# A change to a kernel

A Trainium2 kernel in Tile for eight cores. Each change is traced through the code before it is run; then its result is given, and at the end why.

## The inputs

From the reference program:

~~~python
kernel_name = 'mk_hybrid_d1_jaxref_r8_a6402f'
~~~

The reference program's inputs, by name, type and shape, before any split over the cores:

~~~text
L0_attn_a_x: bfloat16 [16, 512, 128]
L0_attn_a_w_in: bfloat16 [384, 128]
L0_attn_a_b_in: bfloat16 [384]
L0_attn_a_w_out: bfloat16 [128, 128]
L0_attn_a_b_out: bfloat16 [128]
L0_attn_b_Wqkv: bfloat16 [384, 128]
L0_attn_b_Wo: bfloat16 [128, 128]
L0_attn_b_log_xi: bfloat16 [16]
L0_attn_b_pi_gate_logit: bfloat16 [16]
L0_attn_b_e_gate_logit: bfloat16 [16]
L0_ffn_gate_w: bfloat16 [16, 128]
L0_ffn_Wg: bfloat16 [16, 256, 128]
L0_ffn_Wu: bfloat16 [16, 256, 128]
L0_ffn_Wd: bfloat16 [16, 128, 256]
L0_ffn_Ws_g: bfloat16 [256, 128]
L0_ffn_Ws_u: bfloat16 [256, 128]
L0_ffn_Ws_d: bfloat16 [128, 256]
~~~

## The kernel

This version passes the check below.

~~~python
import math
import numpy as np
import concourse.bass as bass
import concourse.tile as tile
from concourse import mybir
F32 = mybir.dt.float32
BF = mybir.dt.bfloat16
HF = mybir.dt.float16
I32 = mybir.dt.int32
AF = mybir.ActivationFunctionType
OP = mybir.AluOpType
AX = mybir.AxisListType
NB = 2
H = 16
RS8 = 1.0 / math.sqrt(8.0)
NEG = -30000.0
BOUND = 60.0
MAGIC = 12582912.0
def input_shard_spec():
    return {"L0_attn_a_x": (("core_a", "core_b", "hbm"), None, None)}
def _consts():
    p = np.arange(128)
    ident = np.eye(128, dtype=np.float32)
    tri = (p[:, None] <= p[None, :]).astype(np.float32)
    ones = np.ones((128, 128), np.float32)
    mk = np.where(p[:, None] > p[None, :], NEG, 0.0).astype(np.float32)
    q64 = np.arange(64)
    mka = np.where((p[:, None] % 64) > q64[None, :], NEG, 0.0)
    mqa = np.where(q64[None, :] > (p[:, None] % 64), NEG, 0.0)
    iota1 = np.broadcast_to((np.arange(64) + 1.0)[None, :], (128, 64))
    ind = np.zeros((128, 512), np.float32)
    ind[0, 0::4] = 1.0
    cb = np.concatenate([ident, tri, ones, mk, mk.T, mka, mqa, iota1, ind], axis=1)
    tok = (np.arange(4)[None, :] * 128 + p[:, None]).astype(np.float32)
    kfrac = np.arange(0, 8, 2, dtype=np.float32) / np.float32(8)
    invf = (np.float32(math.pi) ** (np.float32(1.0) - kfrac)).astype(np.float32)
    th1 = (tok[:, :, None] * invf[None, None, :]).astype(np.float32)
    posc = tok - 256.0
    cf = np.concatenate([ident, th1.reshape(128, 16), posc, np.full((128, 4), -0.5, np.float32), ones], axis=1)
    return cb.astype(np.float16), cf.astype(np.float32)
def kernel(tc, ins, outs):
    nc = tc.nc
    V, A, G, T, S = nc.vector, nc.scalar, nc.gpsimd, nc.tensor, nc.sync
    out = outs[0]
    cb_np, cf_np = _consts()
    cb_d = nc.inline_tensor(cb_np, name="cbf")
    cf_d = nc.inline_tensor(cf_np, name="cfp")
    from contextlib import ExitStack
    es = ExitStack()
    with es:
        cp = es.enter_context(tc.tile_pool(name="cp", bufs=1))
        wp = es.enter_context(tc.tile_pool(name="wp", bufs=2))
        pp = es.enter_context(tc.tile_pool(name="pp", bufs=2, space=bass.MemoryType.PSUM))
        turn = {"n": 0, "alone": False}
        def wtag():
            turn["n"] ^= 1
            return "W1" if turn["alone"] or turn["n"] else "W0"
        def PW(bank=None):
            return pp.tile([128, 512], F32, name="pw", tag=wtag() if bank is None else f"W{bank}", bufs=1)
        def PWB(bank=None):
            return pp.tile([128, 1024], HF, name="pwb", tag=wtag() if bank is None else f"W{bank}", bufs=1)
        def PSB():
            return pp.tile([128, 2048], HF, name="psb", tag="S", bufs=3)
        def both(g0, g1, lead):
            for _ in range(lead):
                next(g0)
                yield
            live = [g0, g1]
            while live:
                for g in list(live):
                    try:
                        next(g)
                        yield
                    except StopIteration:
                        live.remove(g)
        def PS2():
            return pp.tile([128, 2, 512], F32, name="ps2", tag="S", bufs=3)
        def after(inst, dep):
            cls = mybir.DependencyClass.NoSync if inst.ins.engine == dep.ins.engine else mybir.DependencyClass.Sync
            tc.add_manual_dep(inst.ins, dep.ins.name, mybir.DependencyInfo(cls, mybir.DependencyReason.DATA),
                              reason="order")
            return inst
        mark = {}
        PX = ins["L0_attn_a_x"]
        xs_all = cp.tile([128, NB, 128], BF, name="xs")
        S.dma_start(out=xs_all[:], in_=PX[:, :, :].rearrange("b (p r) d -> p b r d", r=4)[:, :, 0, :])
        xs = [xs_all[:, b:b + 1, :] for b in range(NB)]
        winT = cp.tile([128, 1, 384], BF, name="winT")
        S.dma_start_transpose(out=winT[:], in_=ins["L0_attn_a_w_in"][:, :])
        xsT = cp.tile([128, 1, NB * 128], BF, name="xsT")
        S.dma_start_transpose(out=xsT[:], in_=PX[:, :, :].rearrange("b (p r) d -> (b p) r d", r=4)[:, 0, :])
        cf = cp.tile([128, cf_np.shape[1]], F32, name="cf")
        S.dma_start(out=cf[:], in_=cf_d[:, :])
        binb = cp.tile([128, 384], BF, name="binb")
        S.dma_start(out=binb[:], in_=ins["L0_attn_a_b_in"][:].unsqueeze(0).to_broadcast([128, 384]))
        cb = cp.tile([128, cb_np.shape[1]], HF, name="cb")
        S.dma_start(out=cb[:], in_=cb_d[:, :])
        gv = cp.tile([128, 3, 16], BF, name="gv")
        for i, nm in enumerate(["L0_attn_b_pi_gate_logit", "L0_attn_b_e_gate_logit", "L0_attn_b_log_xi"]):
            S.dma_start(out=gv[:, i, :], in_=ins[nm][:].unsqueeze(0).to_broadcast([128, 16]))
        woaT = cp.tile([128, 1, 128], BF, name="woaT")
        S.dma_start_transpose(out=woaT[:], in_=ins["L0_attn_a_w_out"][:, :])
        bout = cp.tile([1, 128], BF, name="bout")
        S.dma_start(out=bout[:], in_=ins["L0_attn_a_b_out"][:].unsqueeze(0))
        xb_all = cp.tile([128, NB, 4, 128], BF, name="xb")
        S.dma_start(out=xb_all[:], in_=PX[:, :, :].rearrange("b (j p) d -> p b j d", p=128))
        xb = [xb_all[:, b] for b in range(NB)]
        gwT = cp.tile([128, 1, 16], BF, name="gwT")
        S.dma_start_transpose(out=gwT[:], in_=ins["L0_ffn_gate_w"][:, :])
        wqkvT = cp.tile([128, 1, 384], BF, name="wqkvT")
        S.dma_start_transpose(out=wqkvT[:], in_=ins["L0_attn_b_Wqkv"][:, :])
        wobT = cp.tile([128, 1, 128], BF, name="wobT")
        S.dma_start_transpose(out=wobT[:], in_=ins["L0_attn_b_Wo"][:, :])
        wsg = cp.tile([128, 1, 256], BF, name="wsg")
        S.dma_start_transpose(out=wsg[:], in_=ins["L0_ffn_Ws_g"][:, :])
        wsu = cp.tile([128, 1, 256], BF, name="wsu")
        S.dma_start_transpose(out=wsu[:], in_=ins["L0_ffn_Ws_u"][:, :])
        wsd = cp.tile([128, 2, 128], BF, name="wsd")
        S.dma_start_transpose(out=wsd[:], in_=ins["L0_ffn_Ws_d"][:, :])
        wgT = cp.tile([128, 1, 4096], BF, name="wgT")
        S.dma_start_transpose(out=wgT[:], in_=ins["L0_ffn_Wg"][:, :, :].rearrange("e f d -> (e f) d"))
        wuT = cp.tile([128, 1, 4096], BF, name="wuT")
        S.dma_start_transpose(out=wuT[:], in_=ins["L0_ffn_Wu"][:, :, :].rearrange("e f d -> (e f) d"))
        wdT = cp.tile([128, 2, 2048], BF, name="wdT")
        S.dma_start_transpose(out=wdT[:], in_=ins["L0_ffn_Wd"][:, :, :].rearrange("e d f -> (e d) f"))
        o = 0
        def take(w):
            nonlocal o
            r = cb[:, o:o + w]
            o += w
            return r
        ident = take(128)
        tri = take(128)
        ones = take(128)
        mk_kq = take(128)
        mk_qk = take(128)
        mka = take(64)
        mqa = take(64)
        iota1 = take(64).rearrange("p (s t) -> p s t", t=2).unsqueeze(1).to_broadcast([128, 16, 32, 2])
        ind = take(512)
        identf = cf[:, 0:128]
        th1 = cf[:, 128:144].rearrange("p (j f) -> p j f", f=4)
        posc = cf[:, 144:148]
        mhalf = cp.tile([128, 4], F32, name="mhalf")
        G.memset(mhalf[:], -0.5)
        onesf = cf[:, 152:280]
        zeros = cp.tile([1, 288], HF, name="zeros")
        G.memset(zeros[:], 0.0)
        QK, VA = [], []
        for b in range(NB):
            t = cp.tile([128, 4, 2, 16, 32], HF, name=f"QK{b}")
            QK.append(t)
            v = cp.tile([128, 4, 16, 9], HF, name=f"VA{b}")
            VA.append(v)
        onesb = cp.tile([128, 128], BF, name="onesb")
        V.memset(onesb[:], 1.0)
        pws = PW()
        T.matmul(pws[:, 0:384], onesb[:], winT[:, 0, :], start=True, stop=True)
        wsum = cp.tile([128, 384], F32, name="wsum")
        A.copy(wsum[:], pws[:, 0:384])
        def ln_stats(x):
            st = wp.tile([128, 4, 6], F32, name="st")
            mv = wp.tile([128, 4, 2], F32, name="mv")
            for j in range(4):
                V.bn_stats(st[:, j, :], x[:, j, :])
            for j in range(4):
                V.bn_aggr(mv[:, j, :], st[:, j, :])
            ve = wp.tile([128, 4], F32, name="ve")
            V.tensor_scalar(ve[:], mv[:, :, 1], 1e-5, None, op0=OP.add)
            rs = wp.tile([128, 4], F32, name="rs")
            G.tensor_tensor(rs[:], ve[:], mhalf[:], op=OP.pow)
            return mv, rs
        def ln_apply(x, mv, rs, dst, act=(), dep=None):
            if act:
                nm = wp.tile([128, 4], F32, name="lnm")
                V.scalar_tensor_tensor(nm[:], mv[:, :, 0], -1.0, rs[:], op0=OP.mult, op1=OP.mult)
            for j in range(4):
                if j in act:
                    A.activation(out=dst[:, j, :], in_=x[:, j, :], func=AF.Identity, scale=rs[:, j:j + 1],
                                 bias=nm[:, j:j + 1])
                else:
                    inst = V.tensor_scalar(dst[:, j, :], x[:, j, :], mv[:, j, 0:1], rs[:, j:j + 1],
                                           op0=OP.subtract, op1=OP.mult)
                    if dep is not None:
                        after(inst, dep)
        xbb = {}
        def row_stats(x):
            st = wp.tile([128, 6], F32, name="sta")
            V.bn_stats(st[:], x[:, 0, :])
            mv = wp.tile([128, 2], F32, name="mva")
            V.bn_aggr(mv[:], st[:])
            ve = wp.tile([128, 1], F32, name="vea")
            V.tensor_scalar(ve[:], mv[:, 1:2], 1e-5, None, op0=OP.add)
            rs = wp.tile([128, 1], F32, name="rsa")
            G.tensor_tensor(rs[:], ve[:], mhalf[:, 0:1], op=OP.pow)
            nmean = wp.tile([128, 1], F32, name="nma")
            V.tensor_scalar(nmean[:], mv[:, 0:1], -1.0, None, op0=OP.mult)
            return nmean, rs
        def attn_a(b):
            pq = PW()
            T.matmul(pq[:, 0:384], xsT[:, 0, 128 * b:128 * b + 128], winT[:, 0, :], start=True, stop=True)
            nmean, rs = row_stats(xs[b])
            yield
            qkv = wp.tile([128, 48, 8], F32, name="qkva")
            qkvf = qkv[:].rearrange("p h d -> p (h d)")
            V.scalar_tensor_tensor(qkvf, wsum[:], nmean[:], pq[:, 0:384], op0=OP.mult, op1=OP.add)
            V.scalar_tensor_tensor(qkvf, qkvf, rs[:], binb[:], op0=OP.mult, op1=OP.add)
            qk = wp.tile([128, 32, 32], HF, name="qka")
            V.memset(qk[:].rearrange("p h r -> p (h r)"), 0.0)
            G.memset(qk[:, 16:32, 24:25], 1.0)
            V.tensor_copy(qk[:, :, 0:8], qkv[:, 0:32, :])
            V.tensor_tensor(qk[:, 0:16, 8:16], qkv[:, 0:16, :], qk[:, 0:16, 0:8], op=OP.subtract)
            V.tensor_tensor(qk[:, 16:32, 16:24], qkv[:, 16:32, :], qk[:, 16:32, 0:8], op=OP.subtract)
            G.tensor_copy(qk[:, 0:16, 16:24], qk[:, 0:16, 0:8])
            G.tensor_copy(qk[:, 16:32, 8:16], qk[:, 16:32, 0:8])
            va = wp.tile([128, 16, 17], HF, name="vaa")
            G.memset(va[:, :, 16:17], 1.0)
            V.tensor_copy(va[:, :, 0:8], qkv[:, 32:48, :])
            V.tensor_tensor(va[:, :, 8:16], qkv[:, 32:48, :], va[:, :, 0:8], op=OP.subtract)
            yield
            ptq = PWB()
            for g in range(8):
                T.transpose(ptq[:, 128 * g:128 * g + 128], qk[:, 4 * g:4 * g + 4, :], ident)
            qkT = wp.tile([128, 8, 128], HF, name="qkaT")
            mark["qkT"] = V.tensor_copy(qkT[:], ptq[:].rearrange("p (a b) -> p a b", b=128))
            def QT(h, sg_):
                return qkT[32 * (h % 4):32 * (h % 4) + 24, h // 4, 64 * sg_:64 * sg_ + 64]
            def KT(h, sg_):
                return qkT[32 * (h % 4):32 * (h % 4) + 24, 4 + h // 4, 64 * sg_:64 * sg_ + 64]
            mx = wp.tile([128, 4, 4], F32, name="mxa")
            for t2 in range(2):
                yield
                s1 = PS2()
                s1v = s1[:, :, 0:256].rearrange("p a (g k) -> p a g k", k=64)
                for g in range(4):
                    for a in range(2):
                        h = 4 * g + 2 * t2 + a
                        for sg_ in range(2):
                            T.matmul(s1v[64 * sg_:64 * sg_ + 64, a, g, :], QT(h, sg_), KT(h, sg_), start=(g == 0),
                                     stop=False, skip_group_check=True)
                for a in range(2):
                    T.matmul(s1v[:, a], ident, mqa.unsqueeze(1).to_broadcast([128, 4, 64]), start=False, stop=True,
                             skip_group_check=True)
                V.tensor_reduce(out=mx[:, 2 * t2:2 * t2 + 2, :], in_=s1v, axis=AX.X, op=OP.max)
            V.tensor_scalar(qk[:, 0:16, 24].rearrange("p (g a) -> p a g", a=4), mx[:], -1.0, None, op0=OP.mult)
            yield
            ptq2 = PWB()
            for g in range(4):
                T.transpose(ptq2[:, 128 * g:128 * g + 128], qk[:, 4 * g:4 * g + 4, :], ident)
            qT2 = wp.tile([128, 4, 128], HF, name="qaT2")
            V.tensor_copy(qT2[:], ptq2[:, 0:512].rearrange("p (a b) -> p a b", b=128))
            pT = wp.tile([128, 4, 4, 64], HF, name="pTa")
            for t2 in range(2):
                yield
                s2 = PS2()
                s2v = s2[:, :, 0:256].rearrange("p a (g k) -> p a g k", k=64)
                for g in range(4):
                    for a in range(2):
                        r0 = 32 * (2 * t2 + a)
                        for sg_ in range(2):
                            sl = slice(64 * sg_, 64 * sg_ + 64)
                            T.matmul(s2v[sl, a, g, :], qkT[r0:r0 + 25, 4 + g, sl], qT2[r0:r0 + 25, g, sl],
                                     start=(g == 0), stop=False, skip_group_check=True)
                for a in range(2):
                    T.matmul(s2v[:, a], ident, mka.unsqueeze(1).to_broadcast([128, 4, 64]), start=False, stop=True,
                             skip_group_check=True)
                mark["pTa"] = A.activation(out=pT[:, 2 * t2:2 * t2 + 2], in_=s2v, func=AF.Exp, scale=RS8)
            yield
            po = PW()
            pov = po[:, 0:272].rearrange("p (h d) -> p h d", d=17)
            for h in range(H):
                for sg_ in range(2):
                    sl = slice(64 * sg_, 64 * sg_ + 64)
                    T.matmul(pov[sl, h, :], pT[sl, h % 4, h // 4, :], va[sl, h, :], start=True, stop=True,
                             skip_group_check=True)
            rc = wp.tile([128, 16], F32, name="rca")
            mark["pv"] = V.reciprocal(rc[:], pov[:, :, 16])
            ol = wp.tile([128, 16, 8], F32, name="ola")
            V.tensor_copy(ol[:], pov[:, :, 8:16])
            on = wp.tile([128, 16, 8], F32, name="ona")
            V.tensor_tensor(on[:], pov[:, :, 0:8], ol[:], op=OP.add)
            V.tensor_tensor(on[:], on[:], rc[:].unsqueeze(2).to_broadcast([128, 16, 8]), op=OP.mult)
            if b == 0:
                pbo = PW()
                after(T.matmul(pbo[:, 0:128], ind[0:1, 0:128], bout[:], start=True, stop=True), mark["pTa"])
                bo = cp.tile([128, 128], F32, name="bo")
                A.copy(bo[:], pbo[:, 0:128])
                for i in range(NB):
                    xbb[i] = wp.tile([128, 4, 128], F32, name="xbb", tag=f"xf0_{i}", bufs=1)
                    G.tensor_tensor(xbb[i][:], xb[i], bo[:].unsqueeze(1).to_broadcast([128, 4, 128]), op=OP.add)
            yield
            pot = PW()
            T.transpose(pot[:, 0:128], on[:].rearrange("p h d -> p (h d)"), identf)
            oT = wp.tile([128, 2, 128, 4], HF, name="oTa")
            V.memset(oT[:].rearrange("p a s r -> p (a s r)"), 0.0)
            V.tensor_copy(oT[:, 0, :, 0], pot[:, 0:128])
            V.tensor_tensor(oT[:, 1, :, 0], pot[:, 0:128], oT[:, 0, :, 0], op=OP.subtract)
            oTf = oT[:].rearrange("p a s r -> p a (s r)")
            pr = PW()
            for j in range(4):
                js = slice(128 * j, 128 * j + 128)
                T.matmul(pr[:, js], oTf[:, 0, js], woaT[:, 0, :], start=True, stop=False)
                T.matmul(pr[:, js], oTf[:, 1, js], woaT[:, 0, :], start=False, stop=True)
            y = wp.tile([128, 4, 128], F32, name="x1", tag=f"x1_{b}", bufs=1)
            V.tensor_tensor(y[:], pr[:].rearrange("p (j d) -> p j d", d=128), xbb[b][:], op=OP.add)
            x1[b] = y
        def head_tiles():
            hd = {"sc": wp.tile([128, 2, 4, 16], F32, name="sc", bufs=1),
                  "scb": wp.tile([128, 2, 4, 16], HF, name="scb", bufs=1)}
            for b in range(NB):
                hd["hb", b] = wp.tile([128, 4, 128], HF, name="hb")
                hd["hT", b] = wp.tile([128, 512], HF, name="hT")
            return hd
        def head(b, x, hd, busy=False):
            pt = PW()
            for j in range(4):
                T.transpose(pt[:, 128 * j:128 * j + 128], x[:, j, :], identf)
            xT32 = wp.tile([128, 512], F32, name="xT32", tag="qka")
            (V.tensor_copy if busy else A.copy)(xT32[:], pt[:])
            mv, rs = ln_stats(x)
            yield "stats"
            ln_apply(x, mv, rs, hd["hb", b], act=(2, 3))
            pl = PW()
            lg = pl[:, 0:64].rearrange("p (j e) -> p j e", e=16)
            for j in range(4):
                T.matmul(lg[:, j, :], xT32[:, 128 * j:128 * j + 128], gwc[:], start=True, stop=True,
                         skip_group_check=True)
            yield
            mx = wp.tile([128, 4], F32, name="mxg")
            V.tensor_reduce(out=mx[:], in_=lg, axis=AX.X, op=OP.max)
            lm = wp.tile([128, 4, 16], F32, name="lm")
            V.tensor_tensor(lm[:], lg, mx[:].unsqueeze(2).to_broadcast([128, 4, 16]), op=OP.subtract)
            V.tensor_tensor(lm[:], lm[:], rs[:, 0:4].unsqueeze(2).to_broadcast([128, 4, 16]), op=OP.mult)
            ex = wp.tile([128, 4, 16], F32, name="ex")
            hd["exi"] = A.activation(out=ex[:], in_=lm[:], func=AF.Exp)
            yield "sums"
            sm = wp.tile([128, 4], F32, name="smg")
            V.tensor_reduce(out=sm[:], in_=ex[:], axis=AX.X, op=OP.add)
            rc = wp.tile([128, 4], F32, name="rcg")
            V.reciprocal(rc[:], sm[:])
            sl = slice(2 * b, 2 * b + 2)
            V.tensor_tensor(hd["sc"][:, :, sl, :], ex[:].rearrange("p (q r) e -> p r q e", r=2),
                            rc[:].rearrange("p (q r) -> p r q", r=2).unsqueeze(3).to_broadcast([128, 2, 2, 16]),
                            op=OP.mult)
            mark["soft"] = G.tensor_copy(hd["scb"][:, :, sl, :], hd["sc"][:, :, sl, :])
            pth = PWB()
            for j in range(4):
                T.transpose(pth[:, 128 * j:128 * j + 128], hd["hb", b][:, j, :], ident)
            V.tensor_copy(hd["hT", b][:], pth[:, 0:512])
        def ffn(xin, li, hd, ys=None):
            x16, hs, xg, wsl, selT, sel, eo = [{} for _ in range(7)]
            hT = [hd["hT", b] for b in range(NB)]
            hb = [hd["hb", b] for b in range(NB)]
            sc, scb, exi = hd["sc"], hd["scb"], hd["exi"]
            if li == 1:
                for b in range(NB):
                    x16[b] = wp.tile([128, 4, 128], HF, name="x16")
                    after(G.tensor_copy(x16[b][:], xin[b][:]), mark["soft"])
            ps = PW()
            for par in range(2):
                sct = T.transpose(ps[0:64, 128 * par:128 * par + 128], sc[:, par].rearrange("p a e -> p (a e)"), identf)
            scT = wp.tile([64, 256], F32, name="scT", bufs=1)
            V.tensor_copy(scT[:], ps[0:64, 0:256])
            top = wp.tile([64, 64], F32, name="top", bufs=1)
            wk = wp.tile([64, 256], F32, name="wk", bufs=1)
            def shared(b, f):
                gu = PS2()
                after(T.matmul(gu[:, 0, :], wsg[:, 0, 128 * f:128 * f + 128], hT[b][:], start=True, stop=True), sct)
                T.matmul(gu[:, 1, :], wsu[:, 0, 128 * f:128 * f + 128], hT[b][:], start=True, stop=True)
                gl = wp.tile([128, 2, 512], HF, name="gls", tag="oTa")
                after(A.activation(out=gl[:, 0, :], in_=gu[:, 0, :], func=AF.Gelu), exi)
                A.copy(gl[:, 1, :], gu[:, 1, :])
                if f == 0:
                    hs[b] = wp.tile([128, 2, 512], HF, name="hs")
                G.tensor_tensor(hs[b][:, f, :], gl[:, 0, :], gl[:, 1, :], op=OP.mult)
            cur = scT
            for r in range(8):
                V.max(top[:, 8 * r:8 * r + 8], cur[:])
                if r < 7:
                    V.match_replace(wk[:], top[:, 8 * r:8 * r + 8], cur[:], -1e30)
                    cur = wk
                if r % 2 == 0:
                    shared(r // 4, (r // 2) % 2)
                yield
            tsw = wp.tile([64, 64], F32, name="tsw", bufs=1)
            V.stream_shuffle(tsw[:], top[:], [(i + 16) % 32 for i in range(32)])
            tm = wp.tile([64, 64], F32, name="tm", bufs=1)
            V.tensor_tensor(tm[:], top[:], tsw[:, ::-1], op=OP.max)
            thr = wp.tile([64, 1], F32, name="thr")
            V.tensor_reduce(out=thr[:], in_=tm[:], axis=AX.X, op=OP.min)
            msk = wp.tile([64, 256], HF, name="msk", bufs=1)
            V.tensor_scalar(msk[:], scT[:], thr[:], None, op0=OP.is_ge)
            yield
            pm = PWB()
            for par in range(2):
                T.transpose(pm[:, 64 * par:64 * par + 64], msk[:, 128 * par:128 * par + 128], ident[0:64, 0:64])
            mt = wp.tile([128, 4, 2, 16], HF, name="mt")
            V.tensor_copy(mt[:].rearrange("p q r e -> p r q e"),
                          pm[:, 0:128].rearrange("p (r q e) -> p r q e", r=2, e=16))
            mtv = mt[:].rearrange("p (b a) r e -> p b (a r) e", b=2)
            pc = PW()
            pos = pc[:, 0:128].rearrange("p (b j e) -> p b j e", b=2, e=16)
            for i in range(3):
                T.matmul(pos[:, :, i + 1:4, :], ones, mtv[:, :, i:i + 1, :].to_broadcast([128, 2, 3 - i, 16]),
                         start=(i == 0), stop=False, skip_group_check=True)
            T.matmul(pc[:, 0:128], tri, mt[:].rearrange("p q r e -> p (q r e)"), start=False, stop=True,
                     skip_group_check=True)
            pmk = wp.tile([128, 8, 16, 2], HF, name="pmk", bufs=1)
            V.tensor_tensor(pmk[:], pc[:, 0:128].rearrange("p (j e) -> p j e", e=16).unsqueeze(3)
                            .to_broadcast([128, 8, 16, 2]),
                            mt[:].rearrange("p q r e -> p (q r) e").unsqueeze(3).to_broadcast([128, 8, 16, 2]),
                            op=OP.mult)
            yield
            po2 = {0: None, 1: None}
            if li == 1:
                pot = PS2()
                for b in range(NB):
                    po2[b] = pot[:, b, :]
                    open_out(po2[b], li, x16[b], hs[b])
            for b in range(NB):
                sel[b] = wp.tile([128, 4, 16, 64], HF, name="sel")
                selT[b] = wp.tile([128, 8, 512], HF, name="selT")
                for j in range(4):
                    V.tensor_tensor(sel[b][:, j].rearrange("p e (s t) -> p e s t", t=2), iota1,
                                      pmk[:, 4 * b + j].unsqueeze(2).to_broadcast([128, 16, 32, 2]), op=OP.is_equal)
                    S.dma_start_transpose(out=selT[b][:, :, 128 * j:128 * j + 128],
                                          in_=sel[b][:, j].rearrange("p e s -> p (e s)"))
                    yield
            mark["selT"] = selT
            def gather(b):
                sf = sel[b][:].rearrange("p j e s -> p j (e s)")
                xg[b] = wp.tile([128, 16, 64], HF, name="xg")
                pg2 = PS2()
                for n in range(2):
                    pg = pg2[:, n, :]
                    for j in range(4):
                        T.matmul(pg, hb[b][:, j, :], sf[:, j, 512 * n:512 * n + 512], start=(j == 0), stop=(j == 3))
                    A.copy(xg[b][:, 8 * n:8 * n + 8, :].rearrange("p e s -> p (e s)"), pg)
                    yield
                pwt = PW()
                wv = pwt[:, 0:16].rearrange("p (q e) -> p q e", e=2)
                for q in range(8):
                    for j in range(4):
                        T.matmul(wv[:, q, :], sf[:, j, 128 * q:128 * q + 128],
                                 scb[:, j % 2, 2 * b + j // 2, 2 * q:2 * q + 2], start=(j == 0), stop=(j == 3),
                                 skip_group_check=True)
                wsl[b] = wp.tile([128, 8], F32, name="wsl")
                V.tensor_copy(wsl[b][0:64, :], wv[0:64, :, 0])
                V.tensor_copy(wsl[b][64:128, :], wv[64:128, :, 1])
                yield
                yield from ffn_back(b, xin[b], li, None if ys is None else ys[b], po2[b], hs[b], xg[b], wsl[b], selT[b])
            yield from both(gather(0), gather(1), 6 if li == 1 else 5)
        def tk(li, j):
            return slice(128 * j, 128 * j + 128) if li == 0 else slice(j, 512, 4)
        def open_out(po, li, x16, hs):
            for j in range(4):
                js = slice(128 * j, 128 * j + 128)
                if li == 1:
                    for jj in range(4):
                        T.matmul(po[32 * jj:32 * jj + 32, js], ident[:, j:128:4], x16[:, jj, :],
                                 start=(j == 0), stop=False, skip_group_check=True)
                for f in range(2):
                    T.matmul(po[:, js], hs[:, f, tk(li, j)], wsd[:, f, :],
                             start=(f == 0 and j == 0 and li == 0), stop=False, skip_group_check=True)
        def ffn_back(b, x, li, y, po, hs, xg, wsl, selT):
            eo = wp.tile([128, 8, 128], HF, name="eo")
            def scatter(po, qs):
                for q in qs:
                    for j in range(4):
                        T.matmul(po[:, 128 * j:128 * j + 128], selT[:, q, tk(li, j)], eo[:, q, :], start=False,
                                 stop=(q == 7), skip_group_check=True)
            for e4 in range(4):
                yield
                gu = PS2()
                g4 = gu[:, 0, :].rearrange("p (e f s) -> p e f s", f=2, s=64)
                u4 = gu[:, 1, :].rearrange("p (e f s) -> p e f s", f=2, s=64)
                for ee in range(4):
                    e = 4 * e4 + ee
                    for f in range(2):
                        c0 = e * 256 + f * 128
                        T.matmul(g4[:, ee, f, :], wgT[:, 0, c0:c0 + 128], xg[:, e, :], start=True, stop=True,
                                 skip_group_check=True)
                        T.matmul(u4[:, ee, f, :], wuT[:, 0, c0:c0 + 128], xg[:, e, :], start=True, stop=True,
                                 skip_group_check=True)
                if e4 == 3:
                    if po is None:
                        po = PS2()[:, 0, :]
                        open_out(po, li, None, hs)
                    scatter(po, range(0, 4))
                gl = wp.tile([128, 512], HF, name="gle")
                A.activation(out=gl[:], in_=gu[:, 0, :], func=AF.Gelu)
                he = wp.tile([128, 4, 2, 64], HF, name="he")
                V.tensor_tensor(he[:].rearrange("p e f s -> p (e f s)"), gl[:], gu[:, 1, :], op=OP.mult)
                pe_ = PW()
                for ee in range(4):
                    e = 4 * e4 + ee
                    sl = slice(64 * (ee % 2), 64 * (ee % 2) + 64)
                    for f in range(2):
                        T.matmul(pe_[sl, 128 * (ee // 2):128 * (ee // 2) + 128], he[:, ee, f, :],
                                 wdT[:, f, 128 * e:128 * e + 128], start=(f == 0), stop=(f == 1),
                                 skip_group_check=True)
                V.tensor_tensor(eo[:, 2 * e4:2 * e4 + 2, :], pe_[:, 0:256].rearrange("p (q d) -> p q d", d=128),
                                wsl[:, 2 * e4:2 * e4 + 2].unsqueeze(2).to_broadcast([128, 2, 128]), op=OP.mult)
            yield
            scatter(po, range(4, 8))
            if li == 0:
                y = wp.tile([128, 4, 128], F32, name="xf", tag=f"xf{li}_{b}", bufs=1)
                V.tensor_tensor(y[:], po.rearrange("p (j d) -> p j d", d=128), x[:], op=OP.add)
                x2[b] = y
            else:
                yf = y[:].rearrange("p j d -> p (j d)")
                V.tensor_copy(yf[:, 0:256], po[:, 0:256])
                A.copy(yf[:, 256:512], po[:, 256:512])
        def make_qT(b, qT, c):
            ptb = PSB()
            t = wp.tile([128, 4, 512], HF, name="qkT", tag=f"qkT{c}")
            for g in range(4):
                for j in range(4):
                    T.transpose(ptb[:, 512 * g + 128 * j:512 * g + 128 * j + 128],
                                QK[b][:, j, c, 4 * g:4 * g + 4, :], ident)
                qT[c, g] = t[:, g, :]
            tf = t[:].rearrange("p c t -> p (c t)")
            V.tensor_copy(tf[:, 0:1024], ptb[:, 0:1024])
            mark["qT", b, c] = (A.copy if b == 0 and c == 1 else V.tensor_copy)(tf[:, 1024:2048], ptb[:, 1024:2048])
        def load_exp(dep):
            after(A.activation(out=dump[:], in_=onesf[0:1, 0:1], func=AF.Exp), dep)
        def attn_b(b, x):
            xn = wp.tile([128, 4, 128], HF, name="xnb", tag="hb")
            mv, rs = ln_stats(x)
            ln_apply(x, mv, rs, xn, act=(2, 3) if b == 0 else (), dep=mark["q12"] if b == 1 else None)
            pt = PWB(b)
            for j in range(4):
                T.transpose(pt[:, 128 * j:128 * j + 128], xn[:, j, :], ident)
            yield
            xnT = wp.tile([128, 512], HF, name="xnbT")
            V.tensor_copy(xnT[:], pt[:, 0:512])
            qk, va = QK[b], VA[b]
            n2 = wp.tile([128, 2, 4, 16], F32, name="n2")
            for c in (1, 0, 2):
                pq = PW(b)
                for j in range(4):
                    T.matmul(pq[:, 128 * j:128 * j + 128], xnT[:, 128 * j:128 * j + 128],
                             wqkvT[:, 0, 128 * c:128 * c + 128], start=True, stop=True)
                if c == 2:
                    vc = (A.copy if b == 0 else V.tensor_copy)(va[:, :, :, 0:8], pq[:].rearrange("p (j h d) -> p j h d", j=4, d=8))
                    if b == 0:
                        load_exp(vc)
                    continue
                qs = wp.tile([128, 512], HF, name="qs")
                first = A.copy(qs[:], pq[:])
                if b == 1:
                    after(first, mark["qT", 0, 0])
                sq = wp.tile([128, 64, 8], BF, name="sq")
                sqf = sq[:].rearrange("p h d -> p (h d)")
                if b == 0:
                    A.activation(out=sqf, in_=pq[:], func=AF.Square)
                else:
                    G.tensor_tensor(sqf, qs[:], qs[:], op=OP.mult)
                t1 = wp.tile([128, 4, 64, 2], HF, name="t1")
                V.tensor_tensor(t1[:].rearrange("p j g t -> p (j g t)"), qs[:], tcos[:].rearrange("p g t -> p (g t)"),
                                op=OP.mult)
                t2 = wp.tile([128, 4, 64, 2], HF, name="t2")
                V.tensor_tensor(t2[:, :, :, ::-1].rearrange("p j g t -> p (j g) t"),
                                qs[:].rearrange("p (g t) -> p g t", t=2), tsin[:], op=OP.mult)
                V.tensor_tensor(qk[:, :, c, :, 0:8], t1[:].rearrange("p j (h f) t -> p j h (f t)", h=16),
                                t2[:].rearrange("p j (h f) t -> p j h (f t)", h=16), op=OP.add)
                V.tensor_reduce(out=n2[:, c].rearrange("p j h -> p (j h)"), in_=sq[:], axis=AX.X, op=OP.add)
                if c == 1:
                    n1 = wp.tile([128, 16], F32, name="n1")
                    V.tensor_reduce(out=n1[:], in_=n2[:, 1].rearrange("p j h -> p h j"), axis=AX.X, op=OP.max)
                    ppn = PS2()
                    pn, pf = ppn[:, 0, :], ppn[:, 1, :]
                    T.transpose(pn[0:16, 0:128], n1[:], identf)
                    km = wp.tile([16, 1], F32, name="km")
                    V.tensor_reduce(out=km[:], in_=pn[0:16, 0:128], axis=AX.X, op=OP.max)
                    dg = wp.tile([16, 16], F32, name="dg")
                    V.tensor_scalar(dg[:], identf[0:16, 0:16], km[:], None, op0=OP.mult)
                    T.matmul(pf[:, 0:16], onesf[0:16, :], dg[:], start=True, stop=True)
                yield
            yield
            qT = {}
            make_qT(b, qT, 1)
            qk2 = wp.tile([128, 4, 16], F32, name="qk2")
            V.tensor_tensor(qk2[:], n2[:, 0], pf[:, 0:16].unsqueeze(1).to_broadcast([128, 4, 16]), op=OP.mult)
            bd = BOUND * math.sqrt(8.0)
            V.tensor_scalar(qk2[:], qk2[:], -0.5 / bd, 0.5 * bd, op0=OP.mult, op1=OP.add)
            V.scalar_tensor_tensor(qk2[:], qk2[:], 0.0, esh[:].unsqueeze(1).to_broadcast([128, 4, 16]),
                                   op0=OP.min, op1=OP.add)
            mark["q12"] = V.tensor_scalar(qk[:, :, 0, :, 12], qk2[:], -60000.0, None, op0=OP.max)
            yield
            make_qT(b, qT, 0)
            yield "qT"
            on = wp.tile([128, 4, 16, 8], HF, name="onb")
            rmin = wp.tile([128, 2], F32, name="rmin")
            for hf in range(2):
                po = pp.tile([128, 4, 8, 9], F32, name="po", tag="W0", bufs=1)
                T.matmul(po[:], zeros[0:1, 0:128], zeros[0:1, 0:288], start=True, stop=False, skip_group_check=True)
                for hp in range(4):
                    for kbs in ((0,), (1,), (2, 3)):
                        yield
                        ps = PS2()
                        offs = {}
                        n = 0
                        for kb in kbs:
                            offs[kb] = n
                            n += 512 - 128 * kb
                        for kb in kbs:
                            c0 = offs[kb]
                            w = 512 - 128 * kb
                            for i in range(2):
                                h = 8 * hf + 2 * hp + i
                                r0 = 32 * (h % 4)
                                T.matmul(ps[:, i, c0:c0 + w], qT[1, h // 4][r0:r0 + 32, 128 * kb:128 * kb + 128],
                                         qT[0, h // 4][r0:r0 + 32, 128 * kb:512], start=True, stop=True,
                                         skip_group_check=True)
                        pT = wp.tile([128, 2, 512], BF, name="pTb", bufs=4)
                        A.activation(out=pT[:, :, 0:n], in_=ps[:, :, 0:n], func=AF.Exp, scale=RS8)
                        if len(kbs) == 1:
                            dg_ = pT[:, :, 0:128]
                            V.tensor_tensor(dg_, dg_, trib[:].unsqueeze(1).to_broadcast([128, 2, 128]), op=OP.mult)
                        else:
                            dg_ = pT[:].rearrange("p i (a c) -> p i a c", a=2)[:, :, :, 0:128]
                            V.tensor_tensor(dg_, dg_, trib[:].unsqueeze(1).unsqueeze(1)
                                            .to_broadcast([128, 2, 2, 128]), op=OP.mult)
                        for i in range(2):
                            h = 8 * hf + 2 * hp + i
                            for kb in kbs:
                                for qb in range(kb, 4):
                                    c0 = offs[kb] + 128 * (qb - kb)
                                    T.matmul(po[:, qb, h % 8, :], pT[:, i, c0:c0 + 128], va[:, kb, h, :],
                                             start=False, stop=(kb == qb), skip_group_check=True)
                V.tensor_reduce(out=rmin[:, hf:hf + 1], in_=po[:, :, :, 8], axis=AX.XY, op=OP.min)
                rc = wp.tile([128, 4, 8], F32, name="rcb")
                V.reciprocal(rc[:], po[:, :, :, 8])
                for j in range(4):
                    V.tensor_tensor(on[:, j, 8 * hf:8 * hf + 8, :], po[:, j, :, 0:8],
                                    rc[:, j, :].unsqueeze(2).to_broadcast([128, 8, 8]), op=OP.mult)
            yield
            V.tensor_scalar(bad[:, 2 * b:2 * b + 2], rmin[:], 1e-27, None, op0=OP.is_lt)
            x3[b] = wp.tile([128, 4, 128], F32, name="x3", tag=f"x1_{b}", bufs=1)
            out_b(b, x, on, x3[b])
        def out_b(b, x, on, y):
            ptb = PWB()
            for j in range(4):
                T.transpose(ptb[:, 128 * j:128 * j + 128], on[:, j].rearrange("p h d -> p (h d)"), ident)
            oT = wp.tile([128, 512], HF, name="oTb")
            V.tensor_copy(oT[:], ptb[:, 0:512])
            pr = PW()
            for j in range(4):
                js = slice(128 * j, 128 * j + 128)
                T.matmul(pr[:, js], oT[:, js], wobT[:, 0, :], start=True, stop=True)
            V.tensor_tensor(y[:], pr[:].rearrange("p (j d) -> p j d", d=128), x[:], op=OP.add)
        def attn_b_slow(b, x, y):
            qT = {}
            make_qT(b, qT, 1)
            make_qT(b, qT, 0)
            va = VA[b]
            on = wp.tile([128, 4, 16, 8], HF, name="onb")
            for h in range(H):
                r0 = 32 * (h % 4)
                st = [PS2(), PS2()]
                sv = [st[0][:, 0, 0:128], st[0][:, 1, 0:256], st[1][:, 0, 0:384], st[1][:, 1, 0:512]]
                mx = wp.tile([128, 4], F32, name="mxs")
                for qb in range(4):
                    nk = 128 * (qb + 1)
                    T.matmul(sv[qb][:, nk - 128:nk], ident, mk_qk, start=True, stop=False, skip_group_check=True)
                    T.matmul(sv[qb], qT[0, h // 4][r0:r0 + 12, 128 * qb:128 * qb + 128],
                             qT[1, h // 4][r0:r0 + 12, 0:nk], start=False, stop=True, skip_group_check=True)
                    V.tensor_reduce(out=mx[:, qb:qb + 1], in_=sv[qb], axis=AX.X, op=OP.max)
                nm = wp.tile([128, 4], F32, name="nms")
                V.tensor_scalar(nm[:], mx[:], -RS8, None, op0=OP.mult)
                po = pp.tile([128, 512], F32, name="po", tag="W0", bufs=1)
                pov = po[:, 0:36].rearrange("p (q d) -> p q d", d=9)
                for qb in range(4):
                    nk = 128 * (qb + 1)
                    pe_ = wp.tile([128, 512], HF, name="pes", tag="gls")
                    A.activation(out=pe_[:, 0:nk], in_=sv[qb], func=AF.Exp, scale=RS8, bias=nm[:, qb:qb + 1])
                    ptb = PWB()
                    for kb in range(qb + 1):
                        T.transpose(ptb[:, 128 * kb:128 * kb + 128], pe_[:, 128 * kb:128 * kb + 128], ident)
                    pts = wp.tile([128, 512], HF, name="pts", tag="gle")
                    A.copy(pts[:, 0:nk], ptb[:, 0:nk])
                    for kb in range(qb + 1):
                        T.matmul(pov[:, qb, :], pts[:, 128 * kb:128 * kb + 128], va[:, kb, h, :],
                                 start=(kb == 0), stop=(kb == qb), skip_group_check=True)
                rc = wp.tile([128, 4], F32, name="rcs")
                V.reciprocal(rc[:], pov[:, :, 8])
                V.tensor_tensor(on[:, :, h, :], pov[:, :, 0:8], rc[:].unsqueeze(2).to_broadcast([128, 4, 8]),
                                op=OP.mult)
            out_b(b, x, on, y)
        def part(g, mark=None):
            for m in g:
                if mark is not None and m == mark:
                    return
                yield
        def drive(*ps):
            live = [[g, 0, n] for g, n in ps]
            while live:
                q = min(live, key=lambda t: t[1] / t[2])
                try:
                    next(q[0])
                    q[1] += 1
                except StopIteration:
                    live.remove(q)
        x1, x2, x3, x4 = [None] * 2, [None] * 2, [None] * 2, [None] * 2
        drive((attn_a(0), 10), (attn_a(1), 10))
        dump = cp.tile([1, 1], F32, name="dump")
        ge = cp.tile([128, 3, 16], F32, name="ge")
        after(A.activation(out=ge[:], in_=gv[:], func=AF.Exp, scale=-1.0), mark["qkT"])
        sg = cp.tile([128, 2, 16], F32, name="sg")
        V.tensor_scalar(sg[:], ge[:, 0:2, :], 1.0, None, op0=OP.add)
        sgr = cp.tile([128, 2, 16], F32, name="sgr")
        V.reciprocal(sgr[:], sg[:])
        cdec = cp.tile([128, 16], F32, name="cdec")
        V.tensor_tensor(cdec[:], sgr[:, 1, :], ge[:, 2, :], op=OP.mult)
        V.tensor_scalar(cdec[:], cdec[:], math.sqrt(8.0), None, op0=OP.mult)
        chi = cp.tile([128, 16], HF, name="chi")
        V.tensor_copy(chi[:], cdec[:])
        clo = cp.tile([128, 16], HF, name="clo")
        V.tensor_tensor(clo[:], cdec[:], chi[:], op=OP.subtract)
        esh = cp.tile([128, 16], F32, name="esh")
        V.tensor_scalar(esh[:], cdec[:], -127.0, 25.0 * math.sqrt(8.0), op0=OP.mult, op1=OP.add)
        V.tensor_scalar(esh[:], esh[:], 0.0, None, op0=OP.min)
        gw32 = cp.tile([128, 16], F32, name="gw32")
        after(G.tensor_copy(gw32[:], gwT[:, 0, :]), mark["qkT"])
        pgm = PW()
        T.matmul(pgm[:, 0:16], onesf, gw32[:], start=True, stop=True)
        gwc = cp.tile([128, 16], F32, name="gwc")
        V.scalar_tensor_tensor(gwc[:], pgm[:, 0:16], -1.0 / 128, gw32[:], op0=OP.mult, op1=OP.add)
        th = cp.tile([128, 4, 16, 4], F32, name="th")
        for j in range(4):
            V.tensor_tensor(th[:, j], th1[:, j, :].unsqueeze(1).to_broadcast([128, 16, 4]),
                            sgr[:, 0, :].unsqueeze(2).to_broadcast([128, 16, 4]), op=OP.mult)
        thf = th[:].rearrange("p j h f -> p (j h f)")
        nn = cp.tile([128, 256], F32, name="nn")
        V.tensor_scalar(nn[:], thf, 1.0 / (2 * math.pi), MAGIC, op0=OP.mult, op1=OP.add)
        V.tensor_scalar(nn[:], nn[:], MAGIC, None, op0=OP.subtract)
        rr = cp.tile([128, 256], F32, name="rr")
        V.scalar_tensor_tensor(rr[:], nn[:], -6.28125, thf, op0=OP.mult, op1=OP.add)
        V.scalar_tensor_tensor(rr[:], nn[:], -(2 * math.pi - 6.28125), rr[:], op0=OP.mult, op1=OP.add)
        V.tensor_scalar(rr[:], rr[:], 3.1415925, -3.1415925, op0=OP.min, op1=OP.max)
        ra = cp.tile([128, 256], F32, name="ra")
        V.scalar_tensor_tensor(ra[:], rr[:], -1.0, rr[:], op0=OP.mult, op1=OP.min)
        V.tensor_scalar(ra[:], ra[:], math.pi / 2, None, op0=OP.add)
        tcos = cp.tile([128, 256, 2], HF, name="tcos")
        after(A.activation(out=tcos[:, :, 0], in_=ra[:], func=AF.Sin), mark["pTa"])
        G.tensor_copy(tcos[:, :, 1], tcos[:, :, 0])
        tsin = cp.tile([128, 256, 2], HF, name="tsin")
        mark["sin"] = after(A.activation(out=tsin[:, :, 0], in_=rr[:], func=AF.Sin), mark["pTa"])
        load_exp(mark["sin"])
        G.tensor_scalar(tsin[:, :, 1], tsin[:, :, 0], -1.0, None, op0=OP.mult)
        def aug(b):
            t = QK[b]
            after(G.memset(t[:].rearrange("p j c h r -> p (j c h r)"), 0.0), mark["soft"])
            G.memset(VA[b][:], 1.0)
            for r, src in ((8, chi), (9, clo)):
                G.tensor_copy(t[:, :, 0, :, r], src[:].unsqueeze(1).to_broadcast([128, 4, 16]))
                G.tensor_scalar(t[:, :, 1, :, r + 2], src[:].unsqueeze(1).to_broadcast([128, 4, 16]), -1.0, None,
                                op0=OP.mult)
                G.tensor_copy(t[:, :, 0, :, r + 2], posc.unsqueeze(2).to_broadcast([128, 4, 16]))
                G.tensor_copy(t[:, :, 1, :, r], posc.unsqueeze(2).to_broadcast([128, 4, 16]))
            G.memset(t[:, :, 1, :, 12], 1.0)
        bad = cp.tile([128, 4], F32, name="bad")
        trib = cp.tile([128, 128], BF, name="trib")
        after(G.tensor_copy(trib[:], tri), mark["pv"])
        for b in range(NB):
            x4[b] = cp.tile([128, 4, 128], BF, name=f"x4_{b}")
        hd0 = head_tiles()
        drive((head(0, x1[0], hd0), 1), (head(1, x1[1], hd0), 1.2))
        for b in range(NB):
            aug(b)
        drive((ffn(x1, 0, hd0), 1))
        b0, b1 = attn_b(0, x2[0]), attn_b(1, x2[1])
        drive((part(b0, "qT"), 8))
        turn["alone"] = True
        drive((b0, 25), (part(b1, "qT"), 10))
        hd1 = head_tiles()
        h0 = head(0, x3[0], hd1, True)
        drive((b1, 25), (part(h0, "stats"), 12))
        turn["alone"] = False
        pb = PW()
        T.matmul(pb[0:1, 0:4], onesf[:, 0:1], bad[:], start=True, stop=True)
        fl = wp.tile([1, 1], F32, name="fl")
        V.tensor_reduce(out=fl[:], in_=pb[0:1, 0:4], axis=AX.X, op=OP.add)
        fi = wp.tile([1, 1], I32, name="fi")
        V.tensor_copy(fi[:], fl[:])
        nbad = nc.values_load(fi[0:1, 0:1], engines=(mybir.EngineType.Activation, mybir.EngineType.PE,
                                                     mybir.EngineType.DVE, mybir.EngineType.Pool),
                              min_val=0, max_val=512)
        drive((h0, 1))
        drive((head(1, x3[1], hd1), 1))
        with tc.If(nbad > 0):
            turn["alone"] = True
            for b in range(NB):
                attn_b_slow(b, x2[b], x3[b])
                drive((head(b, x3[b], hd1), 1))
        turn["alone"] = False
        ov = out[:, :, :].rearrange("(r b) (p j) d -> b p r (j d)", b=2, j=4)
        def exchange(b):
            ev = QK[b][:].rearrange("p j c h r -> p (j c h r)").rearrange("p (r f) -> p r f", r=8).bitcast(BF)
            mine = x4[b][:].rearrange("p j d -> p (j d)")
            if b == 0:
                for i in range(NB):
                    G.tensor_copy(QK[i][:, 0, 0, 0, 0:1], mark["selT"][0][:, 0, 384:385])
                    G.tensor_copy(QK[i][:, 0, 0, 0, 0:1], mark["selT"][1][:, 0, 384:385])
            with tc.collective(replica_groups=[list(range(8))], shared_outs=[ev], sems=1) as cc:
                (recv,) = cc.sems
                inc = cc.remote_dma_broadcast_einops(ev, mine, remote_sem=recv, repeat="R p f -> S p R f")
                cc.wait_inc(recv, inc, acquire=[ev])
            for r in range(0, 8, 4):
                S.dma_start(out=ov[b, :, r:r + 4], in_=ev[:, r:r + 4, :])
        drive((ffn(x3, 1, hd1, x4), 1))
        exchange(0)
        exchange(1)
~~~

## The check

Each version is built for the chip and then run in the instruction-level simulator with its race detector on. The run must end, and the outputs must be finite and agree with the reference within bounds. A version can fail by a data race, a semaphore race, a deadlock, NaN or inf, wrong values, a read of memory that it has not written, or a refusal by the build. The simulator fills memory that was never written with NaN and refuses most reads of bytes that still belong to an earlier tile. Tile gives a tile its slot at its first write; tiles of one tag take their slots in the order in which the code first writes them, while other ready work may be reordered; a deadlock over slots is found when the kernel is built.

## Change 1, to the kernel above

~~~diff
--- before.py
+++ after.py
@@ -568,11 +568,14 @@
                 if c == 1:
                     n1 = wp.tile([128, 16], F32, name="n1")
                     V.tensor_reduce(out=n1[:], in_=n2[:, 1].rearrange("p j h -> p h j"), axis=AX.X, op=OP.max)
-                    ppn = PS2()
-                    pn, pf = ppn[:, 0, :], ppn[:, 1, :]
-                    T.transpose(pn[0:16, 0:128], n1[:], identf)
+                    if b == 0:
+                        ppn = PS2()
+                        pn, pf = ppn[:, 0, :], ppn[:, 1, :]
+                    else:
+                        pn = pf = PW(b)
+                    T.transpose(pn[0:16, 128:256], n1[:], identf)
                     km = wp.tile([16, 1], F32, name="km")
-                    V.tensor_reduce(out=km[:], in_=pn[0:16, 0:128], axis=AX.X, op=OP.max)
+                    V.tensor_reduce(out=km[:], in_=pn[0:16, 128:256], axis=AX.X, op=OP.max)
                     dg = wp.tile([16, 16], F32, name="dg")
                     V.tensor_scalar(dg[:], identf[0:16, 0:16], km[:], None, op0=OP.mult)
                     T.matmul(pf[:, 0:16], onesf[0:16, :], dg[:], start=True, stop=True)
@@ -635,20 +638,22 @@
                 for j in range(4):
                     V.tensor_tensor(on[:, j, 8 * hf:8 * hf + 8, :], po[:, j, :, 0:8],
                                     rc[:, j, :].unsqueeze(2).to_broadcast([128, 8, 8]), op=OP.mult)
-            yield
+            yield "tail"
             V.tensor_scalar(bad[:, 2 * b:2 * b + 2], rmin[:], 1e-27, None, op0=OP.is_lt)
             x3[b] = wp.tile([128, 4, 128], F32, name="x3", tag=f"x1_{b}", bufs=1)
-            out_b(b, x, on, x3[b])
+            yield from out_b(b, x, on, x3[b])
         def out_b(b, x, on, y):
             ptb = PWB()
             for j in range(4):
                 T.transpose(ptb[:, 128 * j:128 * j + 128], on[:, j].rearrange("p h d -> p (h d)"), ident)
             oT = wp.tile([128, 512], HF, name="oTb")
             V.tensor_copy(oT[:], ptb[:, 0:512])
+            yield
             pr = PW()
             for j in range(4):
                 js = slice(128 * j, 128 * j + 128)
                 T.matmul(pr[:, js], oT[:, js], wobT[:, 0, :], start=True, stop=True)
+            yield
             V.tensor_tensor(y[:], pr[:].rearrange("p (j d) -> p j d", d=128), x[:], op=OP.add)
         def attn_b_slow(b, x, y):
             qT = {}
@@ -687,7 +692,8 @@
                 V.reciprocal(rc[:], pov[:, :, 8])
                 V.tensor_tensor(on[:, :, h, :], pov[:, :, 0:8], rc[:].unsqueeze(2).to_broadcast([128, 4, 8]),
                                 op=OP.mult)
-            out_b(b, x, on, y)
+            for _ in out_b(b, x, on, y):
+                pass
         def part(g, mark=None):
             for m in g:
                 if mark is not None and m == mark:
@@ -773,10 +779,14 @@
         b0, b1 = attn_b(0, x2[0]), attn_b(1, x2[1])
         drive((part(b0, "qT"), 8))
         turn["alone"] = True
-        drive((b0, 25), (part(b1, "qT"), 10))
+        drive((part(b0, "tail"), 25), (part(b1, "qT"), 10))
         hd1 = head_tiles()
-        h0 = head(0, x3[0], hd1, True)
-        drive((b1, 25), (part(h0, "stats"), 12))
+        def finish0():
+            yield from b0
+            h = mark["h0"] = head(0, x3[0], hd1, True)
+            yield
+            yield from part(h, "stats")
+        drive((b1, 25), (finish0(), 12))
         turn["alone"] = False
         pb = PW()
         T.matmul(pb[0:1, 0:4], onesf[:, 0:1], bad[:], start=True, stop=True)
@@ -787,7 +797,7 @@
         nbad = nc.values_load(fi[0:1, 0:1], engines=(mybir.EngineType.Activation, mybir.EngineType.PE,
                                                      mybir.EngineType.DVE, mybir.EngineType.Pool),
                               min_val=0, max_val=512)
-        drive((h0, 1))
+        drive((mark["h0"], 1))
         drive((head(1, x3[1], hd1), 1))
         with tc.If(nbad > 0):
             turn["alone"] = True
~~~

### Trace

1. Hunks in order.
- `attn_b`, c == 1: for b == 1, `pn = pf = PW(b)` replaces `PS2()`. This moves from tag S (bufs=3) to tag W1 (bufs=1). The transpose and its reduce move to columns 128:256; `pf[:, 0:16]` stays.
- End of `attn_b`: the yield becomes `yield "tail"`, and `out_b` is consumed by `yield from`.
- `out_b`: two yields make it a generator; it uses `PWB()` and `PW()`.
- `attn_b_slow`: `out_b` is drained by a for loop.
- Driver: b0 stops at "tail"; `finish0` runs the rest of b0, then makes head 0 and runs it to "stats" beside b1.
- `drive((mark["h0"], 1))` replaces `drive((h0, 1))`.

2. Operands of the new c == 1 tile. `PW(1)` is `pp.tile([128, 512], F32, ..., tag="W1", bufs=1)`, one 2 KiB bank. The transpose of `n1` [128,16] gives [16,128] fp32 in partitions 0:16, columns 128:256. The reduce reads that range, so every byte it reads was written. The matmul then writes columns 0:16 on 128 partitions with start=True. Does that start destroy the transpose? The Trainium skill's PSUM page says that `first_mm` clears bits over the bank's written quadrants, not data, and `km` has been read before then anyway, since `dg` depends on `km` and the matmul on `dg`. Legal and ordered. For b == 0 both moved ranges lie in `ppn[:, 0, :]`, 512 columns wide, and `pf` is the other bank. That closes.

3. Slot order on W1 for b == 1. The tiles of that tag in `attn_b(1)` up to its `"qT"` yield, in order of first write:
- `pt = PWB(1)`, read by the copy to `xnT`;
- `pq` for c = 1, call it pq1, read by `first = A.copy(qs[:], pq[:])`; with b == 1, `sq` comes from `qs` on G;
- the new `pn = pf`, call it F, first written by `T.transpose(pn[0:16, 128:256], n1[:], identf)`;
- `pq` for c = 0, call it pq0, first written by the loop's `T.matmul(pq[:, 128 * j:...], ...)`;
- `pq` for c = 2, call it pq2.
There is one slot. Could b0 put tiles between these? During `drive((part(b0, "tail"), 25), (part(b1, "qT"), 10))` b0 is in its head-pair loop, which uses PS2 and `po` on W0, and stops before `out_b`. So W1 belongs to b1 alone in this span.

4. Trip c = 1. pt is released once `xnT` is copied. pq1 gets the slot, is written by four matmuls, and is released after the copy to `qs`. `n2[:, 1]` is reduced from `sq`, `n1` from `n2[:, 1]`; none of that needs another W1 tile. F can take the slot: its transpose, `km`, `dg` and the `pf` matmul all proceed. So far there is no wait that cannot be met.

5. Question: when is F released, and does pq0 need it sooner? F's last access is not in this trip. After the c loop comes
`V.tensor_tensor(qk2[:], n2[:, 0], pf[:, 0:16].unsqueeze(1).to_broadcast([128, 4, 16]), op=OP.mult)`.
A tile's release depends on all its accessors, so F holds W1 until this instruction completes. That instruction also reads `n2[:, 0]`. Its writer is the c = 0 trip's `V.tensor_reduce(out=n2[:, c]..., in_=sq[:], ...)`. There `sq` comes from `G.tensor_tensor(sqf, qs[:], qs[:], op=OP.mult)`, `qs` from `A.copy(qs[:], pq[:])`, and that `pq` is pq0.

6. Following the chain round: pq0's first matmul waits for the only W1 slot, held by F. F waits for the `qk2` product. The product waits for `n2[:, 0]`, which waits for `sq`, for `qs`, for pq0. This is a cycle. Could reordering help, with pq0 written before F? Tiles of one tag are first written in the code's order, and F's transpose precedes pq0's matmuls there. Even the reverse order is not offered by the loop `for c in (1, 0, 2)`. Could the scheduler give pq0 another bank? The tag has bufs=1, and `PW(b)` names W1 explicitly, so no second slot exists.

7. Why the version before did not meet this: `ppn` sat in tag S with three slots, so it could live across trips c = 0 and c = 2 while W1 turned over. In the changed code b == 0 still uses that form; only b == 1 closes the cycle. The condition `if b == 0` is a Python constant per generator, so the b == 1 branch is certainly traced.

8. The remaining hunks. `out_b` as generator: its `ptb` is read into `oT` before the first yield. `pr` is written before the second yield and read after it. While b0's tail runs in `finish0`, b1's pair loop uses only S and W0, so W1 has no rival. If b1's own tail later alternates with head 0, `pr` and head's `pt` may stand in sequence on W1, but the add that reads `pr` needs `wobT`, `oT` and `x` only, not head 0's tile, so no cycle forms there.

9. The drivers. `part(b0, "tail")` returns while `b0` stays referenced by the outer name, so `yield from b0` resumes it after the marked yield. `x3[0]` is assigned there before `head(0, x3[0], ...)` is built. `mark["h0"]` is set inside `finish0`, which `drive` runs to exhaustion before `drive((mark["h0"], 1))`. The for loop in `attn_b_slow` exhausts `out_b`, so all its instructions are traced. `bad[:, 0:2]` is written by the resumed b0 before the flag matmul, as `drive` ends first. These close.

10. Weighing. The tracing itself shows no bad operand or index. The one fault is the W1 cycle of steps 5 and 6, and it holds on every schedule: F must outlive pq0, yet pq0 must take F's only slot. No instruction after it can be reached, so no value or race fault precedes it. The expected result is a deadlock over slots, found when the kernel is built.

Verdict before the run: it deadlocks (chance of passing: 2 in 100).

### Result

The version deadlocked.

~~~text
concourse.bass_interp.DeadlockException: Deadlock detected!
Tile pw_1480 (needed by I-1481, InstMatmult from kernel.py::542) is waiting for a slot of tag 'W1' of pool 'pp' (bufs=1); all of that tag's slots are held by pw_1433.
Tile po_1824 (needed by I-1825, InstMatmult from kernel.py::600) is waiting for a slot of tag 'W0' of pool 'pp' (bufs=1); all of that tag's slots are held by po_1627.
If the tiles on a line above must be live at the same time, raise bufs= for their tag or give some of them another tag.
Core 0, ins I-1482, InstMatmult from kernel.py::542 deadlocked waiting for instruction I-1481, InstMatmult from kernel.py::542 to start in instruction I-1482
Core 0, ins I-1483, InstMatmult from kernel.py::542 deadlocked waiting for instruction I-1481, InstMatmult from kernel.py::542 to start in instruction I-1483
Core 0, ins I-1486, InstTensorCopy from kernel.py::550 deadlocked waiting for instruction I-1481, InstMatmult from kernel.py::542 to complete in instruction I-1486
Core 0, ins I-1486, InstTensorCopy from kernel.py::550 deadlocked waiting for instruction I-1483, InstMatmult from kernel.py::542 to complete in instruction I-1486
Core 0, ins I-1486, InstTensorCopy from kernel.py::550 deadlocked waiting for instruction I-1484, InstMatmult 
~~~

## Trying a fix

Steps 5 and 6 found this fault. `pw_1433` is F; `pw_1480` is pq0, first written by I-1481 at line 542; I-1486 is its copy at line 550. The `po_1824`/`po_1627` line is likely a consequence. A repair must end F's life before pq0.

~~~diff
--- before.py
+++ after.py
@@ -580,4 +580,5 @@
                     V.tensor_scalar(dg[:], identf[0:16, 0:16], km[:], None, op0=OP.mult)
                     T.matmul(pf[:, 0:16], onesf[0:16, :], dg[:], start=True, stop=True)
+                    V.tensor_copy(n1[:], pf[:, 0:16])
                 yield
             yield
@@ -585,5 +586,5 @@
             make_qT(b, qT, 1)
             qk2 = wp.tile([128, 4, 16], F32, name="qk2")
-            V.tensor_tensor(qk2[:], n2[:, 0], pf[:, 0:16].unsqueeze(1).to_broadcast([128, 4, 16]), op=OP.mult)
+            V.tensor_tensor(qk2[:], n2[:, 0], n1[:].unsqueeze(1).to_broadcast([128, 4, 16]), op=OP.mult)
             bd = BOUND * math.sqrt(8.0)
             V.tensor_scalar(qk2[:], qk2[:], -0.5 / bd, 0.5 * bd, op0=OP.mult, op1=OP.add)
~~~

F's last reader becomes a copy inside trip c = 1, which needs nothing from pq0, so W1 turns over. `n1` is [128, 16] in F32 and already read by the transpose, so its reuse needs no SBUF space and keeps the values exact. It now lives until `qk2`; two slots serve two calls. The remaining risk is a second slot cycle where b0's tail and head 0 run beside b1, but each W1 tile there is read without needing a later one. Chance of passing: 88 in 100.

The patched version passed the check.

The run confirms that the build no longer deadlocks and that values and races pass the check; the patched version was not run on a chip. The patch cures the fault, and b == 1 keeps its norm tile on W1. It costs one more Vector copy per call, unneeded for b == 0, whose tile stays in tag S; a guard `if b == 1` on the copy would also have to let `qk2` read `pf` for b == 0, since `n1` would still hold the key maxima there. Ending F's life before pq0 is not the only repair, as the text before the patch has it: a separate slot for F also breaks the cycle. The generator hunks passed only together with the rest, so none is proven alone. The patch leaves every W0 tile as it was and the build completes, so the W0 line was a consequence; the chain of waits that leads to it is not printed.

## Why change 1 failed

The rule comes from the code and the message: two tiles that must be live together cannot share a tag with one slot. Before the change `pf` was protected by tag S, with bufs=3, where it could stay live across the later trips while W1 turned over. `V.tensor_copy(n1[:], pf[:, 0:16])` now makes the norm tile's last read precede the next `pq`.

On a chip. The build stops while the instructions are being ordered, so no program exists and nothing reaches a chip.

The trace in hindsight. Steps 5 and 6 decided it, and the result settles the slot question of step 6. Step 10 is false in "No instruction after it can be reached": po_1627 holds W0 and slots are given at first write, so later-numbered work of the other generator had been ordered. Step 8 holds that `pr` and head 0 close no cycle on W1; the patched version, which passes with that code unchanged, bears this out. No second fault showed.

To carry over. When a tile moves to a tag with fewer slots, find its last reader and check whether that reader depends, directly or through other work, on a later tile of the same tag that must wait for its slot; if so, end the tile's use earlier, for example by copying it out, or give it a separate slot.
